# A change to a kernel

A Trainium2 kernel in raw Bass. Each change is traced through the code before it is run; then its result is given, and at the end why.

## The kernel

This version passes the check below. Parts that the changes do not touch are left out, as marked.

~~~python
from contextlib import ExitStack
import concourse.bass as bass
from concourse import mybir
F32 = mybir.dt.float32
F32R = mybir.dt.float32r
ALU = mybir.AluOpType
ACT = mybir.ActivationFunctionType
AX_X = mybir.AxisListType.X
P = 128
B, S = 4, 512
NT = S // P
H, HD = 16, 64
NP = H // 2
K = 64
NC = S // K
D = H * HD
W = NP * HD
E0, TOP0 = 16, 32
AH, AD = 16, 8
QH = 4
NQ = AH // QH
E1, F1, R1 = 4, 512, 4
NF = F1 // P
CONST = {}
def constants(np):
    cols, at = [], 0
# ... lines 27 to 39 left out
    put("slots", np.tile(np.arange(1, TOP0 + 1)[None], (P, 1)))
    low = (np.arange(E1)[None, :] < np.arange(E1)[:, None]).astype(np.float32)
    put("lower", np.tile(low.reshape(1, -1), (P, 1)))
# ... lines 43 to 52 left out
def build(nc, A, out, const_d, dbg=None):
    with ExitStack() as ctx:
        def sb(name, shape, dt=F32):
            return ctx.enter_context(nc.sbuf_tensor(name, shape, dt))
        def sem(name):
            return ctx.enter_context(nc.semaphore(name))
        bank = [ctx.enter_context(nc.psum_tensor(f"bank{n}", [P, 512], F32)) for n in range(8)]
# ... lines 60 to 69 left out
        def sb(name, shape, dt=F32):
            return first_layer.enter_context(nc.sbuf_tensor(name, shape, dt))
        PIECE = B * W
        arena = sb("arena", [P, 10 * PIECE])
        def piece(k, n=PIECE, off=0):
            return arena[:, k * PIECE + off:k * PIECE + off + n]
        def C(name):
            at, rows, width = CONST[name]
            return cst[0:rows, at:at + width]
        ident, half, half_t = C("ident"), C("half"), C("half_t")
        xn = sb("xn", [P, B * NT, P])
        st = sb("st", [P, 4, B * NT])
        xnT = sb("xnT", [P, B * S])
        xsq = piece(0).rearrange("p (t d) -> p t d", d=P)
        wq = piece(1, D)
        wk = piece(1, D, D)
        wu = piece(5, D, D)
        W1s = piece(3, NP * HD).rearrange("p (a d) -> p a d", a=NP)
        wkh, wkl, wqh, wql, wuh, wul = (sb(n, [P, D], F32R) for n in ("wkh", "wkl", "wqh", "wql", "wuh", "wul"))
        wv = piece(7, D, D)
        wo = piece(8, D).rearrange("p (a c) -> p a c", a=NP)
        wog = sb("wog", [P, NP, P])
        wqT = piece(6, D).rearrange("p (a c) -> p a c", a=NP)
        gam = sb("gam", [P, NP])
        bet = sb("bet", [P, NP])
        gamB = piece(6, D, D)
        gg = sb("gg", [P, D])
# ... lines 97 to 104 left out
        eta = sb("eta", [P, NC, 2, H])
        Wbd = sb("Wbd", [P, B, NP, P])
        Bst = sb("Bst", [2, 2, D])
        m0 = sb("m0", [P, 2, 2 * H])
        Wqo = sb("Wqo", [P, P])
        bo0 = sb("bo0", [P, 1])
        attnT = sb("attnT", [P, B * S])
# ... lines 112 to 120 left out
        AT = piece(9, PIECE // 2, PIECE // 2).rearrange("p (u w) -> p u w", u=2)
        BE = B * E0
        wg0 = sb("wg0", [P, E0])
        wgP = sb("wgP", [P, B, BE])
        bg0 = sb("bg0", [BE, 1])
        ew = [sb(f"ew{n}", [P, E0, P]) for n in range(2)] + [piece(9).rearrange("p (e o) -> p e o", e=E0)]
        eb = sb("eb", [P, 3, E0])
        b3s = sb("b3s", [P, E0 // 4])
        lgt = piece(9, S)[0:BE]
        wrk = piece(9, 2 * S, 2 * S).rearrange("p (k s) -> p k s", k=2)[0:BE]
        m8 = sb("m8", [BE, 4, 8])
        es = sb("es", [BE, 4])
        rkp = piece(5, 2 * S).rearrange("p (k s) -> p k s", k=2)[0:BE]
        rpT = sb("rpT", [P, 2, NT, BE])
        OH = piece(0, 2 * PIECE).rearrange("p (q t k) -> p q t k", q=2, t=NT)
        WP = piece(2).rearrange("p (t k) -> p t k", t=NT)
        WPT = piece(3, 4 * PIECE).rearrange("p (b g s) -> p b g s", b=B, g=E0 // 4)
# ... lines 138 to 142 left out
        def sb(name, shape, dt=F32):
            return ctx.enter_context(nc.sbuf_tensor(name, shape, dt))
        QW = QH * 32
# ... lines 146 to 191 left out
        L_ = {n: sem("L" + n) for n in N_L1}
        ld_m = sem("ld_m")
        wg_v, lg_p, lg_v, ex_a, rk_v, rT_p, rT_a = (sem(n) for n in ("wg_v", "lg_p", "lg_v", "ex_a", "rk_v", "rT_p", "rT_a"))
        oh_v, wp_g, mj_p, mj_a, sc_p, x1_v = (sem(n) for n in ("oh_v", "wp_g", "mj_p", "mj_a", "sc_p", "x1_v"))
        ld_x, ld_c, ld_w, ld_s = sem("ld_x"), sem("ld_c"), sem("ld_w"), sem("ld_s")
        ln_sq, ln_sd, ln_xn = sem("ln_sq"), sem("ln_sd"), sem("ln_xn")
# ... lines 198 to 200 left out
        prep_v, prep_g, prep_a, prep_p = sem("prep_v"), sem("prep_g"), sem("prep_a"), sem("prep_p")
        lr_p, lr_v, lr_a, eta_v = sem("lr_p"), sem("lr_v"), sem("lr_a"), sem("eta_v")
        state_v = sem("state_v")
        N_UNIT = ("pj_p", "pj_a", "z_p", "sqz_a", "ss_v", "sd_a", "s1_v", "xh_v", "t_g", "gx_v", "a_v", "c_v", "q_g", "w1_v", "s2_v", "v_g",
                  "w_v", "gw_g", "dw_p", "up_v", "zq_p", "zs_a", "sq_v", "sdq_a", "rq_v", "A_v", "at_p", "at_a", "att_p", "att_a", "xc_a", "xc_v")
        U_ = {n: sem(n) for n in N_UNIT}
        z_g, ld_e, ld_k = sem("z_g"), sem("ld_e"), sem("ld_k")
        block = ctx.enter_context(nc.Block())
        @block.sync
        def _(sp):
            sp.dma_start(x[:, :, :], A["L0_attn_hidden_states"].rearrange("b (t p) d -> p (b t) d", p=P)).then_inc(ld_x, 16)
            sp.dma_start(wk[:, :], A["L0_attn_wk"]).then_inc(ld_w, 16)
            sp.dma_start(wv[:, :], A["L0_attn_wv"]).then_inc(ld_w, 16)
            sp.dma_start(wq[:, :], A["L0_attn_wq"]).then_inc(ld_w, 16)
# ... lines 215 to 242 left out
        N_W, N_S, N_M = 6, 2 + 4 + 2 + 8, 5 + 5
# ... lines 244 to 246 left out
        def counted(n):
            return not isinstance(n, int) or n > 0
        N_2 = 9
        SCORES = {2: 1, 3: 1, 4: 1, 5: 1, 6: 1, 7: 1, 8: 1, 10: 1, 12: 1, 14: 1, 16: 1, 17: 1, 18: 1, 19: 1, 20: 1, 21: 1}
        @block.scalar
        def _(act):
            act.dma_start(cst[:, :], const_d).then_inc(ld_c, 16)
            g = A["L0_attn_gamma"].rearrange("h a d -> a (h d)")
            act.dma_start(gamB[:, :], g.broadcast_to([P, D])).then_inc(ld_s, 16)
            act.dma_start(th[:, :], A["L0_attn_theta"].rearrange("h d a -> a (h d)").broadcast_to([P, D])).then_inc(ld_s, 16)
            act.wait_ge(z_g, 1)
            for r in (0, 32):
                act.dma_start(gb2[r:r + 1, 0, :], g).then_inc(ld_s, 16)
                act.dma_start(gb2[r:r + 1, 1, :], A["L0_attn_beta"].rearrange("h a d -> a (h d)")).then_inc(ld_s, 16)
            for n in range(2):
                act.dma_start(Bst[:, n, :], A["L0_attn_b1"].rearrange("h a d -> a (h d)").broadcast_to([2, D])).then_inc(ld_s, 16)
            for hh in range(2):
                gr = A["L0_attn_gamma"].rearrange("(a h) o d -> h o a d", h=2)[hh]
                br = A["L0_attn_beta"].rearrange("(a h) o d -> h o a d", h=2)[hh]
                act.dma_start(gam[hh * 64:hh * 64 + 64, :], gr[0].rearrange("a d -> d a"), allow_slow_non_contiguous=True).then_inc(ld_s, 16)
                act.dma_start(bet[hh * 64:hh * 64 + 64, :], br[0].rearrange("a d -> d a"), allow_slow_non_contiguous=True).then_inc(ld_s, 16)
                tr = A["L0_attn_theta_bias"].rearrange("h o d -> o (h d)")
                act.dma_start(tb[hh * 64:hh * 64 + 64, :], tr.broadcast_to([64, H])).then_inc(ld_s, 16)
                act.dma_start(alpha[hh * 64:hh * 64 + 64, :], A["L0_attn_alpha"].rearrange("(k o) -> k o", o=1)).then_inc(ld_s, 16)
            act.wait_ge(ln_xn, 1)
            act.activation(xsq[:, :, :], xn[:, :, :], ACT.Square).then_inc(ln_sq, 1)
            act.wait_ge(ln_xn, 2)
            act.wait_ge(ld_c, 16)
            act.activation(st[:, 2, :], st[:, 1, :], ACT.Sqrt, bias=C("ln_eps"), scale=1.0 / P).then_inc(ln_sd, 1)
            for n in range(4):
                act.wait_ge(tr_n, n + 1)
                act.activation(xnT[:, n * 512:(n + 1) * 512], bank[n][:, :], ACT.Copy).then_inc(tr_c, 1)
            act.wait_ge(tr_c, 4)
            act.activation(xch[:, :].rearrange("p (b c) -> p b c", b=B), xnT[:, :].rearrange("p (b s) -> p b s", b=B)[:, :, 0:K], ACT.Copy).then_inc(U_["xc_a"], 1)
            act.wait_ge(lr_v, 1)
            act.activation(eta[:, :, :, :], eta[:, :, :, :], ACT.Sigmoid).then_inc(lr_a, 1)
            act.wait_ge(prep_p, 1)
            for n in range(2):
                act.activation(wqT[:, 4 * n:4 * n + 4, :], bank[5 + n][:, :], ACT.Copy).then_inc(prep_a, 1)
            act.wait_ge(prep_p, 2)
            act.activation(Wqo[:, :], bank[7][:, 0:P], ACT.Copy).then_inc(prep_a, 1)
            act.activation(bo0[:, :], bank[7][:, P:P + 1], ACT.Copy).then_inc(prep_a, 1)
            act.wait_ge(lg_v, 2)
            act.activation(rkp[:, 1, :], lgt[:, :], ACT.Exp, bias=es[:, 0:1], accum_out=es[:, 1:2]).then_inc(ex_a, 1)
            act.wait_ge(rT_p, 1)
            act.activation(rpT[:, :, :, :], bank[1][:, :].rearrange("p (k t r) -> p k t r", k=2, t=NT), ACT.Copy).then_inc(rT_a, 1)
            def evac(dst, m, n):
                act.wait_ge(U_["pj_p"], n)
                act.activation(dst, bank[2 + m % 2][:, :], ACT.Copy).then_inc(U_["pj_a"], 1)
            def tokens_of(i):
                act.activation(xch[:, :].rearrange("p (b c) -> p b c", b=B), xnT[:, :].rearrange("p (b s) -> p b s", b=B)[:, :, bass.ds(i * K, K)],
                               ACT.Copy).then_inc(U_["xc_a"], 1)
            def keys(n):
                for m in range(4):
                    evac(kT[:, 2 * m:2 * m + 2, :, :].rearrange("p a b c -> p (a b c)"), m, n + m + 1)
            keys(0)
            def chunk(i, live=True, before=True, more=True):
                j = i - 1
                def sqz_(u):
                    if live:
                        act.wait_ge(U_["z_p"], 4 * i + u + 1)
                        act.activation(sqz[:, u % 2, :], bank[u % 2][:, :], ACT.Square).then_inc(U_["sqz_a"], 1)
                def xku(u):
                    if live:
                        if u == 0 and before:
                            act.wait_ge(U_["dw_p"], 4 * i)
                        evac(XK[:, u, :], 0, 16 * i + 4 + 2 * u + 1)
                        evac(U[:, u, :], 1, 16 * i + 4 + 2 * u + 2)
                def std(u):
                    if live:
                        act.wait_ge(U_["ss_v"], 4 * i + u + 1)
                        act.activation(sm[:, u, 1, :], sm[:, u, 0, :], ACT.Sqrt, bias=C("ttt_eps"), scale=1.0 / HD).then_inc(U_["sd_a"], 1)
                def zqs(u):
                    if before:
                        act.wait_ge(U_["zq_p"], 4 * j + u + 1)
                        act.activation(sq2[:, u % 2, :], bank[6][:, :], ACT.Square).then_inc(U_["zs_a"], 1)
                def stdq(u):
                    if before:
                        act.wait_ge(U_["sq_v"], 4 * j + u + 1)
                        act.activation(rq[:, u, 1, :], rq[:, u, 0, :], ACT.Sqrt, bias=C("ttt_eps"), scale=1.0 / HD).then_inc(U_["sdq_a"], 1)
                def turned(u):
                    if before:
                        act.wait_ge(U_["at_p"], 4 * j + u + 1)
                        act.activation(AT[:, u % 2, :], bank[7][:, :], ACT.Copy).then_inc(U_["at_a"], 1)
                def att(g):
                    if before:
                        act.wait_ge(U_["att_p"], 2 * j + g + 1)
                        act.activation(attnT[:, :].rearrange("p (b s) -> p b s", b=B)[:, 2 * g:2 * g + 2, bass.ds(j * K, K)],
                                       bank[7][:, 0:P].rearrange("p (b s) -> p b s", b=2), ACT.Identity, bias=bo0[:, :]).then_inc(U_["att_a"], 1)
                sqz_(0), sqz_(1), std(0), xku(0), std(1), zqs(0), sqz_(2), stdq(0), std(2), xku(1), zqs(1), sqz_(3), stdq(1), std(3)
                xku(2), turned(0), zqs(2), stdq(2), xku(3), turned(1), att(0), zqs(3), stdq(3)
                if live:
                    for m in range(4):
                        evac(qT[:, 2 * m:2 * m + 2, :, :].rearrange("p a b c -> p (a b c)"), m, 16 * i + 12 + m + 1)
                turned(2)
                if more:
                    tokens_of(i + 1)
                turned(3), att(1)
                if more:
                    keys(16 * i + 16)
            chunk(0, before=False)
            with act.Fori(1, NC - 1) as i:
# ... lines 349 to 443 left out
        def _(dve):
            n = [0]
            def link(ins):
                n[0] += 1
                ins.then_inc(vs, 1)
                dve.wait_ge(vs, n[0])
            dve.wait_ge(ld_x, 16)
            bc = lambda t: t.unsqueeze(2).broadcast_to([P, B * NT, P])
            link(dve.tensor_reduce(st[:, 0, :], x[:, :, :], AX_X, ALU.add))
            link(dve.tensor_scalar(st[:, 3, :], st[:, 0, :], 1.0 / P, None, ALU.mult))
            dve.tensor_tensor(xn[:, :, :], x[:, :, :], bc(st[:, 3, :]), ALU.subtract).then_inc(ln_xn, 1)
            dve.wait_ge(ln_sq, 1)
            dve.tensor_reduce(st[:, 1, :], xsq[:, :, :], AX_X, ALU.add).then_inc(ln_xn, 1)
            dve.wait_ge(ln_sd, 1)
            link(dve.reciprocal(st[:, 3, :], st[:, 2, :]))
            for b in range(B):
                dve.tensor_tensor(xn[:, b * NT:(b + 1) * NT, :], xn[:, b * NT:(b + 1) * NT, :],
                                  st[:, 3, b * NT:(b + 1) * NT].unsqueeze(2).broadcast_to([P, NT, P]), ALU.mult).then_inc(ln_xn, 1)
            dve.wait_ge(ld_w, 16 * N_W)
            dve.wait_ge(ld_s, 16 * N_S)
            link(dve.tensor_tensor(th[:, :], th[:, :], wk[:, :], ALU.mult))
            dve.tensor_reduce(Th[:, :], th[:, :].rearrange("p (h c) -> p h c", h=H), AX_X, ALU.add).then_inc(prep_v, 1)
            link(dve.tensor_tensor(wu[:, :], wk[:, :], wv[:, :], ALU.subtract))
            link(dve.tensor_tensor(wu[:, :], wu[:, :], gamB[:, :], ALU.mult))
            dve.tensor_copy(wkh[:, :], wk[:, :])
            dve.tensor_copy(wqh[:, :], wq[:, :])
            link(dve.tensor_copy(wuh[:, :], wu[:, :]))
            dve.tensor_tensor(wkl[:, :], wk[:, :], wkh[:, :], ALU.subtract)
            dve.tensor_tensor(wql[:, :], wq[:, :], wqh[:, :], ALU.subtract)
            dve.tensor_tensor(wul[:, :], wu[:, :], wuh[:, :], ALU.subtract).then_inc(prep_v, 1)
            dve.wait_ge(U_["xc_a"], 1)
            dve.tensor_tensor(xcl[:, :].rearrange("p (b c) -> p b c", b=B), xnT[:, :].rearrange("p (b s) -> p b s", b=B)[:, :, 0:K],
                              xch[:, :].rearrange("p (b c) -> p b c", b=B), ALU.subtract).then_inc(U_["xc_v"], 1)
            dve.tensor_tensor(gg[:, :], gamB[:, :], gamB[:, :], ALU.mult).then_inc(prep_v, 1)
            dve.wait_ge(z_g, 2)
            link(dve.tensor_scalar(ones[:, :], ident[0:64, :], 0.0, 1.0, ALU.mult, ALU.add))
            link(dve.tensor_tensor(gb2[:, 0, :], gb2[:, 0, :], gb2[:, 1, :], ALU.mult))
            link(dve.tensor_copy(gbr[:, :], gb2[:, 0, :]))
            dve.tensor_tensor(gbr[32:33, :], gb2[32:33, 0, :], gbr[32:33, :], ALU.subtract).then_inc(prep_v, 1)
            dve.tensor_tensor(wog[:, :, :], wo[:, :, :], gam[:, :].unsqueeze(2).broadcast_to([P, NP, P]), ALU.mult).then_inc(prep_v, 1)
            link(dve.tensor_reduce(m0[:, 0, 0:NP], W1s[:, :, :], AX_X, ALU.add))
            link(dve.tensor_scalar(m0[:, 1, 0:NP], m0[:, 0, 0:NP], 1.0 / HD, None, ALU.mult))
            for b in range(B):
                for hh in range(2):
                    r = slice(hh * 64, hh * 64 + 64)
                    dve.tensor_tensor(Wbd[r, b, :, hh * 64:hh * 64 + 64], W1s[r, :, :], m0[r, 1, 0:NP].unsqueeze(2).broadcast_to([64, NP, HD]),
                                      ALU.subtract).then_inc(state_v, 1)
            b0 = Bst[:, :, :].rearrange("p g (h c) -> p (g h) c", h=H)
            dve.wait_ge(state_v, 2 * B)
            link(dve.tensor_reduce(m0[0:2, 0, :], b0, AX_X, ALU.add))
            link(dve.tensor_scalar(m0[0:2, 1, :], m0[0:2, 0, :], 1.0 / HD, None, ALU.mult))
            dve.tensor_tensor(b0, b0, m0[0:2, 1, :].unsqueeze(2).broadcast_to([2, 2 * H, HD]), ALU.subtract).then_inc(state_v, 1)
            link(dve.tensor_scalar(rate[:, :], alpha[:, :], C("token_rate"), 0.0, ALU.add, ALU.max))
            link(dve.tensor_scalar(rate[:, :], rate[:, :], 1.0 / HD, None, ALU.mult))
            dve.wait_ge(lr_p, 1)
            dve.tensor_tensor(eta[:, :, :, :].rearrange("p i g h -> p (i g) h"), bank[4][:, 0:NC * 2 * H].rearrange("p (i h) -> p i h", h=H),
                              tb[:, :].unsqueeze(1).broadcast_to([P, NC * 2, H]), ALU.add).then_inc(lr_v, 1)
            dve.wait_ge(lr_a, 1)
            dve.tensor_scalar(eta[:, :, :, :], eta[:, :, :, :], rate[:, :], None, ALU.mult).then_inc(eta_v, 1)
            dve.wait_ge(eta_v, 1)
            dve.wait_ge(ld_m, 16 * N_M)
            link(dve.memset(wgP[:, :, :], 0.0))
            for b in range(B):
                last = dve.tensor_copy(wgP[:, b, b * E0:(b + 1) * E0], wg0[:, :])
            last.then_inc(wg_v, 1)
            for j in range(4):
                r = slice(32 * j, 32 * j + 32)
                dve.tensor_copy(b3s[r, :], eb[r, 2, :].rearrange("p (g j) -> p j g", j=4)[:, j, :])
            link(dve.memset(wrk[:, 1, :], 1.0))
            dve.wait_ge(lg_p, 1)
            dve.tensor_scalar(lgt[:, :], bank[0][0:BE, :], bg0[:, :], None, ALU.add).then_inc(lg_v, 1)
            dve.wait_ge(lg_v, 1)
            for k in range(TOP0 // 8):
                left = lgt[:, :] if k == 0 else wrk[:, 0, :]
                link(dve.max(m8[:, k, :], left))
                if k == 0:
                    dve.tensor_scalar(es[:, 0:1], m8[:, 0, 0:1], -1.0, None, ALU.mult).then_inc(lg_v, 1)
                link(dve.match_replace(wrk[:, 0, :], m8[:, k, :], left, -3.0e38))
            dve.wait_ge(ex_a, 1)
            link(dve.tensor_tensor(wrk[:, 0, :], lgt[:, :], wrk[:, 0, :], ALU.not_equal))
            link(dve.tensor_tensor_scan(lgt[:, :], wrk[:, 1, :], wrk[:, 0, :], 0.0, ALU.mult, ALU.add))
            dve.tensor_tensor(rkp[:, 0, :], lgt[:, :], wrk[:, 0, :], ALU.mult).then_inc(rk_v, 1)
            link(dve.reciprocal(es[:, 2:3], es[:, 1:2]))
            dve.tensor_scalar(rkp[:, 1, :], rkp[:, 1, :], es[:, 2:3], None, ALU.mult).then_inc(rk_v, 1)
            g3 = lambda t: t.rearrange("p (h c) -> p h c", h=8)
            per = lambda t: t.unsqueeze(2).broadcast_to([P, 8, HD])
            def chunk(i, live=True, before=True, more=True):
                j = i - 1
                def Xa(u):
                    if live:
                        dve.wait_ge(U_["sqz_a"], 4 * i + u + 1)
                        dve.tensor_reduce(sm[:, u, 0, :], g3(sqz[:, u % 2, :]), AX_X, ALU.add).then_inc(U_["ss_v"], 1)
                def Xb(u):
                    if live:
                        n = 4 * i + u + 1
                        dve.wait_ge(U_["sd_a"], n)
                        dve.reciprocal(sm[:, u, 2, :], sm[:, u, 1, :]).then_inc(U_["s1_v"], 1)
                        dve.wait_ge(U_["s1_v"], n)
                        dve.tensor_tensor(g3(xh[:, u, :]), g3(bank[u % 2][:, :]), per(sm[:, u, 2, :]), ALU.mult).then_inc(U_["xh_v"], 1)
# ... lines 543 to 556 left out
                def R(u):
                    if live:
                        n = 4 * i + u + 1
                        dve.wait_ge(U_["q_g"], n)
                        dve.tensor_reduce(sm[:, u, 6, :], g3(t1[:, u, :]), AX_X, ALU.add).then_inc(U_["w1_v"], 1)
                        dve.wait_ge(U_["w1_v"], n)
                        dve.tensor_scalar(sm[:, u, 4, :], sm[:, u, 6, :], 1.0 / HD, None, ALU.mult).then_inc(U_["s2_v"], 1)
                def Wd(u):
                    if live:
                        dve.wait_ge(U_["v_g"], 4 * i + u + 1)
                        dve.wait_ge(U_["c_v"], 12 * i + 3 * u + 3)
                        dve.tensor_tensor(gw[:, u, :], gw[:, u, :], t1[:, u, :], ALU.subtract).then_inc(U_["w_v"], 1)
# ... lines 569 to 579 left out
                def Qa(u):
                    if before:
                        dve.wait_ge(U_["zs_a"], 4 * j + u + 1)
                        dve.tensor_reduce(rq[:, u, 0, :], g3(sq2[:, u % 2, :]), AX_X, ALU.add).then_inc(U_["sq_v"], 1)
                def Qb(u):
                    if before:
                        dve.wait_ge(U_["sdq_a"], 4 * j + u + 1)
                        dve.reciprocal(rq[:, u, 2, :], rq[:, u, 1, :]).then_inc(U_["rq_v"], 1)
                        dve.wait_ge(U_["rq_v"], 4 * j + u + 1)
                        dve.tensor_tensor(g3(Am[:, u % 2, :]), g3(bank[6][:, :]), per(rq[:, u, 2, :]), ALU.mult).then_inc(U_["A_v"], 1)
                Xa(0), Xa(1), Xb(0), Xb(1), Qa(0), G(0), Xa(2), Qb(0), Xb(2), Qa(1), G(1), Xa(3), Qb(1), Xb(3), R(0), Qa(2), G(2), R(1)
                Qb(2), Wd(0), Qa(3), G(3), Qb(3)
                if more:
                    dve.wait_ge(U_["xc_a"], i + 2)
                    dve.tensor_tensor(xcl[:, :].rearrange("p (b c) -> p b c", b=B), xnT[:, :].rearrange("p (b s) -> p b s", b=B)[:, :, bass.ds((i + 1) * K, K)],
                                      xch[:, :].rearrange("p (b c) -> p b c", b=B), ALU.subtract).then_inc(U_["xc_v"], 1)
                R(2), Wd(1), up(0), R(3), Wd(2), up(1), Wd(3), up(2), up(3)
            chunk(0, before=False)
# ... lines 598 to 647 left out
                def link(ins):
                    n1[0] += 1
                    ins.then_inc(L_["v1"], 1)
                    dve.wait_ge(L_["v1"], at + n1[0])
# ... lines 652 to 790 left out
        def _(pool):
            pool.memset(gb2[:, :, :], 0.0).then_inc(z_g, 1)
            pool.memset(Wbd[:, :, :, :], 0.0).then_inc(z_g, 1)
            pool.wait_ge(prep_v, 3)
            g3 = lambda t: t.rearrange("p (h c) -> p h c", h=8)
            per = lambda t: t.unsqueeze(2).broadcast_to([P, 8, HD])
            def chunk(i):
                def t(u):
                    pool.wait_ge(U_["xh_v"], 4 * i + u + 1)
                    pool.tensor_tensor(t1[:, u, :], xh[:, u, :], gg[:, 512 * (u % 2):512 * (u % 2) + 512], ALU.mult).then_inc(U_["t_g"], 1)
                def q(u):
# ... lines 802 to 821 left out
        def _(pe):
            pe.wait_ge(ld_c, 16)
            for b in range(B):
                pe.wait_ge(ln_xn, 3 + b)
                for t in range(NT):
                    last = pe.transpose(bank[b][:, t * P:(t + 1) * P], xn[:, b * NT + t, :], ident)
                last.then_inc(tr_n, 1)
            pe.wait_ge(tr_c, 4)
            pe.wait_ge(prep_v, 1)
            for i in range(NC):
                for b in range(B):
                    last = pe.matmul(bank[4][b % 2 * 64:b % 2 * 64 + 64, (i * 2 + b // 2) * H:(i * 2 + b // 2 + 1) * H],
                                     xnT[:, b * S + i * K:b * S + (i + 1) * K], Th[:, :], start=True, stop=True, skip_group_check=True)
            last.then_inc(lr_p, 1)
            pe.wait_ge(ld_w, 16 * N_W)
            pe.wait_ge(ld_s, 16 * N_S)
            for a in range(NP):
                last = pe.transpose(bank[5 + a // 4][:, a % 4 * P:(a % 4 + 1) * P], wq[:, a * P:(a + 1) * P], ident)
            last.then_inc(prep_p, 1)
            pe.wait_ge(prep_a, 2)
            for a in range(NP):
                pe.matmul(bank[7][:, 0:P], wqT[:, a, :], wo[:, a, :], start=(a == 0), stop=(a == NP - 1))
            for a in range(NP):
                last = pe.matmul(bank[7][:, P:P + 1], wo[:, a, :], bet[:, a:a + 1], start=(a == 0), stop=(a == NP - 1))
            last.then_inc(prep_p, 1)
            pe.wait_ge(wg_v, 1)
            for b in range(B):
                last = pe.matmul(bank[0][0:BE, :], wgP[:, b, :], xnT[:, b * S:(b + 1) * S], start=(b == 0), stop=(b == B - 1))
            last.then_inc(lg_p, 1)
            pe.wait_ge(rk_v, 2)
            for k in range(2):
                for t in range(NT):
                    last = pe.transpose(bank[1][:, (k * NT + t) * BE:(k * NT + t + 1) * BE], rkp[:, k, t * P:(t + 1) * P], ident[0:BE, 0:BE])
            last.then_inc(rT_p, 1)
            def mm3(to, lh, ll, rh, rl, start=True, stop=True):
                pe.matmul(to, lh, rh, start=start, stop=False, skip_group_check=True)
                pe.matmul(to, ll, rh, start=False, stop=False, skip_group_check=True)
                return pe.matmul(to, lh, rl, start=False, stop=stop, skip_group_check=True)
            def features(m, n, wh, wl):
                if counted(n):
                    pe.wait_ge(U_["pj_a"], n)
                to = bank[2 + m % 2]
                for k in range(2):
                    a = slice((2 * m + k) * P, (2 * m + k + 1) * P)
                    last = mm3(to[:, k * 256:(k + 1) * 256], wh[:, a], wl[:, a], xch[:, :], xcl[:, :])
                last.then_inc(U_["pj_p"], 1)
            pe.wait_ge(prep_v, 2)
            pe.wait_ge(U_["xc_v"], 1)
            for m in range(4):
                features(m, m - 1, wkh, wkl)
            pe.wait_ge(state_v, 2 * B + 1)
            pe.wait_ge(prep_v, 5)
            pe.wait_ge(prep_a, 4)
            def chunk(i, live=True, before=True, more=True):
                j = i - 1
                def through(u, T, to):
# ... lines 878 to 884 left out
                def Z(u):
                    if live:
                        if u == 0:
                            pe.wait_ge(U_["pj_a"], 16 * i + 4)
                        if before:
                            pe.wait_ge(U_["up_v"], 4 * i - 3 + u)
                        if counted(4 * i + u - 1):
                            pe.wait_ge(U_["xh_v"], 4 * i + u - 1)
                        through(u, kT, bank[u % 2]).then_inc(U_["z_p"], 1)
                def Zq(u):
                    if before:
                        if u == 0:
                            pe.wait_ge(U_["pj_a"], 16 * j + 16)
                            pe.wait_ge(U_["up_v"], 4 * i)
                        else:
                            pe.wait_ge(U_["A_v"], 4 * j + u)
                        through(u, qT, bank[6]).then_inc(U_["zq_p"], 1)
                def xku(u):
                    if live:
                        g, hf = u // 2, u % 2
                        xs, ws = slice(g * P, (g + 1) * P), slice(hf * 512, (hf + 1) * 512)
                        pe.wait_ge(U_["pj_a"], 16 * i + 3 + 2 * u)
                        mm3(bank[2][:, :], xch[:, xs], xcl[:, xs], wkh[:, ws], wkl[:, ws]).then_inc(U_["pj_p"], 1)
                        pe.wait_ge(U_["pj_a"], 16 * i + 4 + 2 * u)
                        pe.matmul(bank[3][:, :], ones[:, :], gbr[:, ws], start=True, stop=False, skip_group_check=True)
                        mm3(bank[3][:, :], xch[:, xs], xcl[:, xs], wuh[:, ws], wul[:, ws], start=False).then_inc(U_["pj_p"], 1)
# ... lines 911 to 933 left out
                def att(g):
                    if before:
                        pe.wait_ge(U_["at_a"], 4 * j + 2 * g + 2)
                        to = bank[7][:, 0:P]
                        for a in range(NP):
                            pe.matmul(to, wog[:, a, :], AT[:, a // 4, a % 4 * P:(a % 4 + 1) * P], start=(a == 0), stop=False, skip_group_check=True)
                        pe.matmul(to, Wqo[:, :], xnT[:, :].rearrange("p (b s) -> p b s", b=B)[:, 2 * g:2 * g + 2, bass.ds(j * K, K)],
                                  start=False, stop=True, skip_group_check=True).then_inc(U_["att_p"], 1)
                Z(0), Z(1), xku(0), Zq(0), Z(2), xku(1), Zq(1), Z(3), xku(2), turn(0), Zq(2), xku(3), turn(1), att(0), Zq(3)
                if live:
                    for m in range(4):
                        features(m, 16 * i + 11 + m, wqh, wql)
                turn(2), turn(3), att(1)
                if more:
                    pe.wait_ge(U_["xc_v"], i + 2)
                    for m in range(4):
                        features(m, 16 * i + 15 + m, wkh, wkl)
                dW(0), dW(1), dW(2), dW(3)
            chunk(0, before=False)
            with pe.Fori(1, NC - 1) as i:
                chunk(i)
# ... lines 955 to 1188 left out
_INS = ["L0_attn_hidden_states", "L0_attn_wq", "L0_attn_wk", "L0_attn_wv", "L0_attn_wo", "L0_attn_W1", "L0_attn_b1", "L0_attn_theta",
# ... lines 1190 to 1192 left out
def kernel(**inputs):
# ... lines 1194 to 1199 left out
    for name in _INS:
        a = _np.ascontiguousarray(inputs[name])
        arrays[f"in_{name}"] = a
        aps[name] = nc.dram_tensor(f"in_{name}", a.shape, _mybir.dt.from_np(a.dtype), kind="ExternalInput").ap()
    c = constants(_np)
    arrays["constants"] = c
    const_d = nc.dram_tensor("constants", c.shape, _mybir.dt.float32, kind="ExternalInput").ap()
    out = nc.dram_tensor("out_0", (B, S, P), _mybir.dt.float32, kind="ExternalOutput").ap()
# ... lines 1208 to 1211 left out
~~~

## The check

Each version is built for the chip and then run in the instruction-level simulator with its race detector on. The run must end, and the outputs must be finite and agree with the reference within bounds. A version can fail by a data race, a semaphore race, a deadlock, NaN or inf, wrong values, a read of memory that it has not written, or a refusal by the build. The simulator fills memory that was never written with NaN and refuses most reads of bytes that still belong to an earlier tile.

## Change 1, to the kernel above

~~~diff
--- before.py
+++ after.py
@@ -105,7 +105,8 @@
         eta = sb("eta", [P, NC, 2, H])
         Wbd = sb("Wbd", [P, B, NP, P])
         Bst = sb("Bst", [2, 2, D])
-        m0 = sb("m0", [P, 2, 2 * H])
+        m0 = sb("m0", [P, 2, NP])
+        mb = sb("mb", [2, 2, 2 * H])
         Wqo = sb("Wqo", [P, P])
         bo0 = sb("bo0", [P, 1])
         attnT = sb("attnT", [P, B * S])
@@ -130,7 +131,7 @@
         wrk = piece(9, 2 * S, 2 * S).rearrange("p (k s) -> p k s", k=2)[0:BE]
         m8 = sb("m8", [BE, 4, 8])
         es = sb("es", [BE, 4])
-        rkp = piece(5, 2 * S).rearrange("p (k s) -> p k s", k=2)[0:BE]
+        rkp = attnT[0:BE, 0:2 * S].rearrange("p (k s) -> p k s", k=2)
         rpT = sb("rpT", [P, 2, NT, BE])
         OH = piece(0, 2 * PIECE).rearrange("p (q t k) -> p q t k", q=2, t=NT)
         WP = piece(2).rearrange("p (t k) -> p t k", t=NT)
@@ -204,6 +205,7 @@
         N_UNIT = ("pj_p", "pj_a", "z_p", "sqz_a", "ss_v", "sd_a", "s1_v", "xh_v", "t_g", "gx_v", "a_v", "c_v", "q_g", "w1_v", "s2_v", "v_g",
                   "w_v", "gw_g", "dw_p", "up_v", "zq_p", "zs_a", "sq_v", "sdq_a", "rq_v", "A_v", "at_p", "at_a", "att_p", "att_a", "xc_a", "xc_v")
         U_ = {n: sem(n) for n in N_UNIT}
+        m0_v = sem("m0_v")
         z_g, ld_e, ld_k = sem("z_g"), sem("ld_e"), sem("ld_k")
         block = ctx.enter_context(nc.Block())
         @block.sync
@@ -254,6 +256,8 @@
             g = A["L0_attn_gamma"].rearrange("h a d -> a (h d)")
             act.dma_start(gamB[:, :], g.broadcast_to([P, D])).then_inc(ld_s, 16)
             act.dma_start(th[:, :], A["L0_attn_theta"].rearrange("h d a -> a (h d)").broadcast_to([P, D])).then_inc(ld_s, 16)
+            act.wait_ge(ln_xn, 1)
+            act.activation(xsq[:, :, :], xn[:, :, :], ACT.Square).then_inc(ln_sq, 1)
             act.wait_ge(z_g, 1)
             for r in (0, 32):
                 act.dma_start(gb2[r:r + 1, 0, :], g).then_inc(ld_s, 16)
@@ -268,8 +272,6 @@
                 tr = A["L0_attn_theta_bias"].rearrange("h o d -> o (h d)")
                 act.dma_start(tb[hh * 64:hh * 64 + 64, :], tr.broadcast_to([64, H])).then_inc(ld_s, 16)
                 act.dma_start(alpha[hh * 64:hh * 64 + 64, :], A["L0_attn_alpha"].rearrange("(k o) -> k o", o=1)).then_inc(ld_s, 16)
-            act.wait_ge(ln_xn, 1)
-            act.activation(xsq[:, :, :], xn[:, :, :], ACT.Square).then_inc(ln_sq, 1)
             act.wait_ge(ln_xn, 2)
             act.wait_ge(ld_c, 16)
             act.activation(st[:, 2, :], st[:, 1, :], ACT.Sqrt, bias=C("ln_eps"), scale=1.0 / P).then_inc(ln_sd, 1)
@@ -278,18 +280,6 @@
                 act.activation(xnT[:, n * 512:(n + 1) * 512], bank[n][:, :], ACT.Copy).then_inc(tr_c, 1)
             act.wait_ge(tr_c, 4)
             act.activation(xch[:, :].rearrange("p (b c) -> p b c", b=B), xnT[:, :].rearrange("p (b s) -> p b s", b=B)[:, :, 0:K], ACT.Copy).then_inc(U_["xc_a"], 1)
-            act.wait_ge(lr_v, 1)
-            act.activation(eta[:, :, :, :], eta[:, :, :, :], ACT.Sigmoid).then_inc(lr_a, 1)
-            act.wait_ge(prep_p, 1)
-            for n in range(2):
-                act.activation(wqT[:, 4 * n:4 * n + 4, :], bank[5 + n][:, :], ACT.Copy).then_inc(prep_a, 1)
-            act.wait_ge(prep_p, 2)
-            act.activation(Wqo[:, :], bank[7][:, 0:P], ACT.Copy).then_inc(prep_a, 1)
-            act.activation(bo0[:, :], bank[7][:, P:P + 1], ACT.Copy).then_inc(prep_a, 1)
-            act.wait_ge(lg_v, 2)
-            act.activation(rkp[:, 1, :], lgt[:, :], ACT.Exp, bias=es[:, 0:1], accum_out=es[:, 1:2]).then_inc(ex_a, 1)
-            act.wait_ge(rT_p, 1)
-            act.activation(rpT[:, :, :, :], bank[1][:, :].rearrange("p (k t r) -> p k t r", k=2, t=NT), ACT.Copy).then_inc(rT_a, 1)
             def evac(dst, m, n):
                 act.wait_ge(U_["pj_p"], n)
                 act.activation(dst, bank[2 + m % 2][:, :], ACT.Copy).then_inc(U_["pj_a"], 1)
@@ -300,6 +290,14 @@
                 for m in range(4):
                     evac(kT[:, 2 * m:2 * m + 2, :, :].rearrange("p a b c -> p (a b c)"), m, n + m + 1)
             keys(0)
+            act.wait_ge(prep_p, 1)
+            for n in range(2):
+                act.activation(wqT[:, 4 * n:4 * n + 4, :], bank[5 + n][:, :], ACT.Copy).then_inc(prep_a, 1)
+            act.wait_ge(prep_p, 2)
+            act.activation(Wqo[:, :], bank[7][:, 0:P], ACT.Copy).then_inc(prep_a, 1)
+            act.activation(bo0[:, :], bank[7][:, P:P + 1], ACT.Copy).then_inc(prep_a, 1)
+            act.wait_ge(lr_v, 1)
+            act.activation(eta[:, :, :, :], eta[:, :, :, :], ACT.Sigmoid).then_inc(lr_a, 1)
             def chunk(i, live=True, before=True, more=True):
                 j = i - 1
                 def sqz_(u):
@@ -312,6 +310,9 @@
                             act.wait_ge(U_["dw_p"], 4 * i)
                         evac(XK[:, u, :], 0, 16 * i + 4 + 2 * u + 1)
                         evac(U[:, u, :], 1, 16 * i + 4 + 2 * u + 2)
+                    if not before and u == 2:
+                        act.wait_ge(lg_v, 2)
+                        act.activation(rkp[:, 1, :], lgt[:, :], ACT.Exp, bias=es[:, 0:1], accum_out=es[:, 1:2]).then_inc(ex_a, 1)
                 def std(u):
                     if live:
                         act.wait_ge(U_["ss_v"], 4 * i + u + 1)
@@ -334,14 +335,21 @@
                         act.activation(attnT[:, :].rearrange("p (b s) -> p b s", b=B)[:, 2 * g:2 * g + 2, bass.ds(j * K, K)],
                                        bank[7][:, 0:P].rearrange("p (b s) -> p b s", b=2), ACT.Identity, bias=bo0[:, :]).then_inc(U_["att_a"], 1)
                 sqz_(0), sqz_(1), std(0), xku(0), std(1), zqs(0), sqz_(2), stdq(0), std(2), xku(1), zqs(1), sqz_(3), stdq(1), std(3)
-                xku(2), turned(0), zqs(2), stdq(2), xku(3), turned(1), att(0), zqs(3), stdq(3)
+                xku(2), turned(0), zqs(2), stdq(2), xku(3), turned(1), att(0), zqs(3)
+                if not live:
+                    stdq(3)
                 if live:
                     for m in range(4):
+                        if m == 2:
+                            stdq(3)
                         evac(qT[:, 2 * m:2 * m + 2, :, :].rearrange("p a b c -> p (a b c)"), m, 16 * i + 12 + m + 1)
                 turned(2)
                 if more:
                     tokens_of(i + 1)
                 turned(3), att(1)
+                if not before:
+                    act.wait_ge(rT_p, 1)
+                    act.activation(rpT[:, :, :, :], bank[7][:, :].rearrange("p (k t r) -> p k t r", k=2, t=NT), ACT.Copy).then_inc(rT_a, 1)
                 if more:
                     keys(16 * i + 16)
             chunk(0, before=False)
@@ -452,6 +460,12 @@
             link(dve.tensor_reduce(st[:, 0, :], x[:, :, :], AX_X, ALU.add))
             link(dve.tensor_scalar(st[:, 3, :], st[:, 0, :], 1.0 / P, None, ALU.mult))
             dve.tensor_tensor(xn[:, :, :], x[:, :, :], bc(st[:, 3, :]), ALU.subtract).then_inc(ln_xn, 1)
+            dve.memset(wrk[:, 1, :], 1.0)
+            link(dve.memset(wgP[:, :, :], 0.0))
+            dve.wait_ge(ld_w, 16 * N_W)
+            dve.tensor_copy(wkh[:, :], wk[:, :])
+            link(dve.tensor_copy(wqh[:, :], wq[:, :]))
+            dve.tensor_tensor(wkl[:, :], wk[:, :], wkh[:, :], ALU.subtract).then_inc(prep_v, 1)
             dve.wait_ge(ln_sq, 1)
             dve.tensor_reduce(st[:, 1, :], xsq[:, :, :], AX_X, ALU.add).then_inc(ln_xn, 1)
             dve.wait_ge(ln_sd, 1)
@@ -459,72 +473,67 @@
             for b in range(B):
                 dve.tensor_tensor(xn[:, b * NT:(b + 1) * NT, :], xn[:, b * NT:(b + 1) * NT, :],
                                   st[:, 3, b * NT:(b + 1) * NT].unsqueeze(2).broadcast_to([P, NT, P]), ALU.mult).then_inc(ln_xn, 1)
-            dve.wait_ge(ld_w, 16 * N_W)
+            dve.wait_ge(ld_m, 16 * N_M)
+            for b in range(B):
+                last = dve.tensor_copy(wgP[:, b, b * E0:(b + 1) * E0], wg0[:, :])
+            last.then_inc(wg_v, 1)
+            for j in range(4):
+                r = slice(32 * j, 32 * j + 32)
+                dve.tensor_copy(b3s[r, :], eb[r, 2, :].rearrange("p (g j) -> p j g", j=4)[:, j, :])
+            link(dve.tensor_reduce(m0[:, 0, 0:NP], W1s[:, :, :], AX_X, ALU.add))
+            dve.tensor_scalar(m0[:, 1, 0:NP], m0[:, 0, 0:NP], 1.0 / HD, None, ALU.mult).then_inc(m0_v, 1)
             dve.wait_ge(ld_s, 16 * N_S)
             link(dve.tensor_tensor(th[:, :], th[:, :], wk[:, :], ALU.mult))
             dve.tensor_reduce(Th[:, :], th[:, :].rearrange("p (h c) -> p h c", h=H), AX_X, ALU.add).then_inc(prep_v, 1)
-            link(dve.tensor_tensor(wu[:, :], wk[:, :], wv[:, :], ALU.subtract))
-            link(dve.tensor_tensor(wu[:, :], wu[:, :], gamB[:, :], ALU.mult))
-            dve.tensor_copy(wkh[:, :], wk[:, :])
-            dve.tensor_copy(wqh[:, :], wq[:, :])
-            link(dve.tensor_copy(wuh[:, :], wu[:, :]))
-            dve.tensor_tensor(wkl[:, :], wk[:, :], wkh[:, :], ALU.subtract)
-            dve.tensor_tensor(wql[:, :], wq[:, :], wqh[:, :], ALU.subtract)
-            dve.tensor_tensor(wul[:, :], wu[:, :], wuh[:, :], ALU.subtract).then_inc(prep_v, 1)
             dve.wait_ge(U_["xc_a"], 1)
             dve.tensor_tensor(xcl[:, :].rearrange("p (b c) -> p b c", b=B), xnT[:, :].rearrange("p (b s) -> p b s", b=B)[:, :, 0:K],
                               xch[:, :].rearrange("p (b c) -> p b c", b=B), ALU.subtract).then_inc(U_["xc_v"], 1)
-            dve.tensor_tensor(gg[:, :], gamB[:, :], gamB[:, :], ALU.mult).then_inc(prep_v, 1)
+            b0 = Bst[:, :, :].rearrange("p g (h c) -> p (g h) c", h=H)
+            link(dve.tensor_reduce(mb[:, 0, :], b0, AX_X, ALU.add))
+            link(dve.tensor_scalar(mb[:, 1, :], mb[:, 0, :], 1.0 / HD, None, ALU.mult))
+            dve.tensor_tensor(b0, b0, mb[:, 1, :].unsqueeze(2).broadcast_to([2, 2 * H, HD]), ALU.subtract).then_inc(state_v, 1)
             dve.wait_ge(z_g, 2)
+            dve.wait_ge(m0_v, 1)
+            for b in range(B):
+                dve.tensor_tensor(Wbd[0:64, b, :, 0:64], W1s[0:64, :, :], m0[0:64, 1, 0:NP].unsqueeze(2).broadcast_to([64, NP, HD]),
+                                  ALU.subtract).then_inc(state_v, 1)
+            link(dve.tensor_tensor(wu[:, :], wk[:, :], wv[:, :], ALU.subtract))
+            link(dve.tensor_tensor(wu[:, :], wu[:, :], gamB[:, :], ALU.mult))
+            link(dve.tensor_copy(wuh[:, :], wu[:, :]))
+            dve.tensor_tensor(wul[:, :], wu[:, :], wuh[:, :], ALU.subtract)
             link(dve.tensor_scalar(ones[:, :], ident[0:64, :], 0.0, 1.0, ALU.mult, ALU.add))
             link(dve.tensor_tensor(gb2[:, 0, :], gb2[:, 0, :], gb2[:, 1, :], ALU.mult))
             link(dve.tensor_copy(gbr[:, :], gb2[:, 0, :]))
             dve.tensor_tensor(gbr[32:33, :], gb2[32:33, 0, :], gbr[32:33, :], ALU.subtract).then_inc(prep_v, 1)
-            dve.tensor_tensor(wog[:, :, :], wo[:, :, :], gam[:, :].unsqueeze(2).broadcast_to([P, NP, P]), ALU.mult).then_inc(prep_v, 1)
-            link(dve.tensor_reduce(m0[:, 0, 0:NP], W1s[:, :, :], AX_X, ALU.add))
-            link(dve.tensor_scalar(m0[:, 1, 0:NP], m0[:, 0, 0:NP], 1.0 / HD, None, ALU.mult))
-            for b in range(B):
-                for hh in range(2):
-                    r = slice(hh * 64, hh * 64 + 64)
-                    dve.tensor_tensor(Wbd[r, b, :, hh * 64:hh * 64 + 64], W1s[r, :, :], m0[r, 1, 0:NP].unsqueeze(2).broadcast_to([64, NP, HD]),
-                                      ALU.subtract).then_inc(state_v, 1)
-            b0 = Bst[:, :, :].rearrange("p g (h c) -> p (g h) c", h=H)
-            dve.wait_ge(state_v, 2 * B)
-            link(dve.tensor_reduce(m0[0:2, 0, :], b0, AX_X, ALU.add))
-            link(dve.tensor_scalar(m0[0:2, 1, :], m0[0:2, 0, :], 1.0 / HD, None, ALU.mult))
-            dve.tensor_tensor(b0, b0, m0[0:2, 1, :].unsqueeze(2).broadcast_to([2, 2 * H, HD]), ALU.subtract).then_inc(state_v, 1)
             link(dve.tensor_scalar(rate[:, :], alpha[:, :], C("token_rate"), 0.0, ALU.add, ALU.max))
             link(dve.tensor_scalar(rate[:, :], rate[:, :], 1.0 / HD, None, ALU.mult))
             dve.wait_ge(lr_p, 1)
             dve.tensor_tensor(eta[:, :, :, :].rearrange("p i g h -> p (i g) h"), bank[4][:, 0:NC * 2 * H].rearrange("p (i h) -> p i h", h=H),
                               tb[:, :].unsqueeze(1).broadcast_to([P, NC * 2, H]), ALU.add).then_inc(lr_v, 1)
+            dve.tensor_tensor(wql[:, :], wq[:, :], wqh[:, :], ALU.subtract).then_inc(prep_v, 1)
             dve.wait_ge(lr_a, 1)
             dve.tensor_scalar(eta[:, :, :, :], eta[:, :, :, :], rate[:, :], None, ALU.mult).then_inc(eta_v, 1)
             dve.wait_ge(eta_v, 1)
-            dve.wait_ge(ld_m, 16 * N_M)
-            link(dve.memset(wgP[:, :, :], 0.0))
-            for b in range(B):
-                last = dve.tensor_copy(wgP[:, b, b * E0:(b + 1) * E0], wg0[:, :])
-            last.then_inc(wg_v, 1)
-            for j in range(4):
-                r = slice(32 * j, 32 * j + 32)
-                dve.tensor_copy(b3s[r, :], eb[r, 2, :].rearrange("p (g j) -> p j g", j=4)[:, j, :])
-            link(dve.memset(wrk[:, 1, :], 1.0))
-            dve.wait_ge(lg_p, 1)
-            dve.tensor_scalar(lgt[:, :], bank[0][0:BE, :], bg0[:, :], None, ALU.add).then_inc(lg_v, 1)
-            dve.wait_ge(lg_v, 1)
-            for k in range(TOP0 // 8):
-                left = lgt[:, :] if k == 0 else wrk[:, 0, :]
-                link(dve.max(m8[:, k, :], left))
-                if k == 0:
-                    dve.tensor_scalar(es[:, 0:1], m8[:, 0, 0:1], -1.0, None, ALU.mult).then_inc(lg_v, 1)
-                link(dve.match_replace(wrk[:, 0, :], m8[:, k, :], left, -3.0e38))
-            dve.wait_ge(ex_a, 1)
-            link(dve.tensor_tensor(wrk[:, 0, :], lgt[:, :], wrk[:, 0, :], ALU.not_equal))
-            link(dve.tensor_tensor_scan(lgt[:, :], wrk[:, 1, :], wrk[:, 0, :], 0.0, ALU.mult, ALU.add))
-            dve.tensor_tensor(rkp[:, 0, :], lgt[:, :], wrk[:, 0, :], ALU.mult).then_inc(rk_v, 1)
-            link(dve.reciprocal(es[:, 2:3], es[:, 1:2]))
-            dve.tensor_scalar(rkp[:, 1, :], rkp[:, 1, :], es[:, 2:3], None, ALU.mult).then_inc(rk_v, 1)
+            def choice(step):
+                if step == 0:
+                    dve.wait_ge(lg_p, 1)
+                    dve.tensor_scalar(lgt[:, :], bank[7][0:BE, :], bg0[:, :], None, ALU.add).then_inc(lg_v, 1)
+                    dve.wait_ge(lg_v, 1)
+                elif step <= TOP0 // 8:
+                    k = step - 1
+                    left = lgt[:, :] if k == 0 else wrk[:, 0, :]
+                    link(dve.max(m8[:, k, :], left))
+                    if k == 0:
+                        dve.tensor_scalar(es[:, 0:1], m8[:, 0, 0:1], -1.0, None, ALU.mult).then_inc(lg_v, 1)
+                    link(dve.match_replace(wrk[:, 0, :], m8[:, k, :], left, -3.0e38))
+                elif step == 5:
+                    dve.wait_ge(ex_a, 1)
+                    link(dve.tensor_tensor(wrk[:, 0, :], lgt[:, :], wrk[:, 0, :], ALU.not_equal))
+                    link(dve.tensor_tensor_scan(lgt[:, :], wrk[:, 1, :], wrk[:, 0, :], 0.0, ALU.mult, ALU.add))
+                else:
+                    dve.tensor_tensor(rkp[:, 0, :], lgt[:, :], wrk[:, 0, :], ALU.mult).then_inc(rk_v, 1)
+                    link(dve.reciprocal(es[:, 2:3], es[:, 1:2]))
+                    dve.tensor_scalar(rkp[:, 1, :], rkp[:, 1, :], es[:, 2:3], None, ALU.mult).then_inc(rk_v, 1)
             g3 = lambda t: t.rearrange("p (h c) -> p h c", h=8)
             per = lambda t: t.unsqueeze(2).broadcast_to([P, 8, HD])
             def chunk(i, live=True, before=True, more=True):
@@ -587,8 +596,9 @@
                         dve.reciprocal(rq[:, u, 2, :], rq[:, u, 1, :]).then_inc(U_["rq_v"], 1)
                         dve.wait_ge(U_["rq_v"], 4 * j + u + 1)
                         dve.tensor_tensor(g3(Am[:, u % 2, :]), g3(bank[6][:, :]), per(rq[:, u, 2, :]), ALU.mult).then_inc(U_["A_v"], 1)
-                Xa(0), Xa(1), Xb(0), Xb(1), Qa(0), G(0), Xa(2), Qb(0), Xb(2), Qa(1), G(1), Xa(3), Qb(1), Xb(3), R(0), Qa(2), G(2), R(1)
-                Qb(2), Wd(0), Qa(3), G(3), Qb(3)
+                step = (lambda n: None) if before else choice
+                Xa(0), Xa(1), Xb(0), Xb(1), step(0), step(1), Qa(0), G(0), Xa(2), Qb(0), Xb(2), step(2), Qa(1), G(1), Xa(3), Qb(1), Xb(3)
+                step(3), R(0), Qa(2), G(2), step(4), R(1), Qb(2), Wd(0), Qa(3), G(3), Qb(3), step(5), step(6)
                 if more:
                     dve.wait_ge(U_["xc_a"], i + 2)
                     dve.tensor_tensor(xcl[:, :].rearrange("p (b c) -> p b c", b=B), xnT[:, :].rearrange("p (b s) -> p b s", b=B)[:, :, bass.ds((i + 1) * K, K)],
@@ -791,7 +801,17 @@
         def _(pool):
             pool.memset(gb2[:, :, :], 0.0).then_inc(z_g, 1)
             pool.memset(Wbd[:, :, :, :], 0.0).then_inc(z_g, 1)
-            pool.wait_ge(prep_v, 3)
+            pool.wait_ge(m0_v, 1)
+            pool.wait_ge(z_g, 2)
+            for b in range(B):
+                pool.tensor_tensor(Wbd[64:128, b, :, 64:128], W1s[64:128, :, :], m0[64:128, 1, 0:NP].unsqueeze(2).broadcast_to([64, NP, HD]),
+                                   ALU.subtract).then_inc(prep_g, 1)
+            pool.wait_ge(prep_g, B)
+            pool.wait_ge(ld_s, 16 * N_S)
+            pool.wait_ge(ld_w, 16 * N_W)
+            pool.tensor_tensor(gg[:, :], gamB[:, :], gamB[:, :], ALU.mult).then_inc(prep_g, 1)
+            pool.tensor_tensor(wog[:, :, :], wo[:, :, :], gam[:, :].unsqueeze(2).broadcast_to([P, NP, P]), ALU.mult).then_inc(prep_g, 1)
+            pool.wait_ge(prep_g, B + 1)
             g3 = lambda t: t.rearrange("p (h c) -> p h c", h=8)
             per = lambda t: t.unsqueeze(2).broadcast_to([P, 8, HD])
             def chunk(i):
@@ -827,32 +847,12 @@
                     last = pe.transpose(bank[b][:, t * P:(t + 1) * P], xn[:, b * NT + t, :], ident)
                 last.then_inc(tr_n, 1)
             pe.wait_ge(tr_c, 4)
-            pe.wait_ge(prep_v, 1)
+            pe.wait_ge(prep_v, 2)
             for i in range(NC):
                 for b in range(B):
                     last = pe.matmul(bank[4][b % 2 * 64:b % 2 * 64 + 64, (i * 2 + b // 2) * H:(i * 2 + b // 2 + 1) * H],
                                      xnT[:, b * S + i * K:b * S + (i + 1) * K], Th[:, :], start=True, stop=True, skip_group_check=True)
             last.then_inc(lr_p, 1)
-            pe.wait_ge(ld_w, 16 * N_W)
-            pe.wait_ge(ld_s, 16 * N_S)
-            for a in range(NP):
-                last = pe.transpose(bank[5 + a // 4][:, a % 4 * P:(a % 4 + 1) * P], wq[:, a * P:(a + 1) * P], ident)
-            last.then_inc(prep_p, 1)
-            pe.wait_ge(prep_a, 2)
-            for a in range(NP):
-                pe.matmul(bank[7][:, 0:P], wqT[:, a, :], wo[:, a, :], start=(a == 0), stop=(a == NP - 1))
-            for a in range(NP):
-                last = pe.matmul(bank[7][:, P:P + 1], wo[:, a, :], bet[:, a:a + 1], start=(a == 0), stop=(a == NP - 1))
-            last.then_inc(prep_p, 1)
-            pe.wait_ge(wg_v, 1)
-            for b in range(B):
-                last = pe.matmul(bank[0][0:BE, :], wgP[:, b, :], xnT[:, b * S:(b + 1) * S], start=(b == 0), stop=(b == B - 1))
-            last.then_inc(lg_p, 1)
-            pe.wait_ge(rk_v, 2)
-            for k in range(2):
-                for t in range(NT):
-                    last = pe.transpose(bank[1][:, (k * NT + t) * BE:(k * NT + t + 1) * BE], rkp[:, k, t * P:(t + 1) * P], ident[0:BE, 0:BE])
-            last.then_inc(rT_p, 1)
             def mm3(to, lh, ll, rh, rl, start=True, stop=True):
                 pe.matmul(to, lh, rh, start=start, stop=False, skip_group_check=True)
                 pe.matmul(to, ll, rh, start=False, stop=False, skip_group_check=True)
@@ -869,9 +869,19 @@
             pe.wait_ge(U_["xc_v"], 1)
             for m in range(4):
                 features(m, m - 1, wkh, wkl)
-            pe.wait_ge(state_v, 2 * B + 1)
-            pe.wait_ge(prep_v, 5)
-            pe.wait_ge(prep_a, 4)
+            pe.wait_ge(ld_w, 16 * N_W)
+            pe.wait_ge(ld_s, 16 * N_S)
+            for a in range(NP):
+                last = pe.transpose(bank[5 + a // 4][:, a % 4 * P:(a % 4 + 1) * P], wq[:, a * P:(a + 1) * P], ident)
+            last.then_inc(prep_p, 1)
+            pe.wait_ge(prep_a, 2)
+            for a in range(NP):
+                pe.matmul(bank[7][:, 0:P], wqT[:, a, :], wo[:, a, :], start=(a == 0), stop=(a == NP - 1))
+            for a in range(NP):
+                last = pe.matmul(bank[7][:, P:P + 1], wo[:, a, :], bet[:, a:a + 1], start=(a == 0), stop=(a == NP - 1))
+            last.then_inc(prep_p, 1)
+            pe.wait_ge(state_v, B + 1)
+            pe.wait_ge(prep_g, B)
             def chunk(i, live=True, before=True, more=True):
                 j = i - 1
                 def through(u, T, to):
@@ -934,21 +944,40 @@
                 def att(g):
                     if before:
                         pe.wait_ge(U_["at_a"], 4 * j + 2 * g + 2)
+                        pe.wait_ge(prep_g, B + 2)
+                        pe.wait_ge(prep_a, 4)
                         to = bank[7][:, 0:P]
                         for a in range(NP):
                             pe.matmul(to, wog[:, a, :], AT[:, a // 4, a % 4 * P:(a % 4 + 1) * P], start=(a == 0), stop=False, skip_group_check=True)
                         pe.matmul(to, Wqo[:, :], xnT[:, :].rearrange("p (b s) -> p b s", b=B)[:, 2 * g:2 * g + 2, bass.ds(j * K, K)],
                                   start=False, stop=True, skip_group_check=True).then_inc(U_["att_p"], 1)
-                Z(0), Z(1), xku(0), Zq(0), Z(2), xku(1), Zq(1), Z(3), xku(2), turn(0), Zq(2), xku(3), turn(1), att(0), Zq(3)
+                Z(0), Z(1)
+                if not before:
+                    pe.wait_ge(prep_a, 4)
+                    pe.wait_ge(wg_v, 1)
+                    for b in range(B):
+                        last = pe.matmul(bank[7][0:BE, :], wgP[:, b, :], xnT[:, b * S:(b + 1) * S], start=(b == 0), stop=(b == B - 1))
+                    last.then_inc(lg_p, 1)
+                    pe.wait_ge(prep_v, 3)
+                xku(0), Zq(0), Z(2), xku(1), Zq(1), Z(3), xku(2), turn(0), Zq(2), xku(3), turn(1), att(0), Zq(3)
                 if live:
+                    if not before:
+                        pe.wait_ge(prep_v, 4)
                     for m in range(4):
                         features(m, 16 * i + 11 + m, wqh, wql)
                 turn(2), turn(3), att(1)
+                if not before:
+                    pe.wait_ge(rk_v, 2)
+                    for k in range(2):
+                        for t in range(NT):
+                            last = pe.transpose(bank[7][:, (k * NT + t) * BE:(k * NT + t + 1) * BE], rkp[:, k, t * P:(t + 1) * P], ident[0:BE, 0:BE])
+                    last.then_inc(rT_p, 1)
                 if more:
                     pe.wait_ge(U_["xc_v"], i + 2)
-                    for m in range(4):
+                for m in range(4):
+                    dW(m)
+                    if more:
                         features(m, 16 * i + 15 + m, wkh, wkl)
-                dW(0), dW(1), dW(2), dW(3)
             chunk(0, before=False)
             with pe.Fori(1, NC - 1) as i:
                 chunk(i)
~~~

### Trace

1. Hunks in order.
 - `m0` shrinks to `[P, 2, NP]`; `mb` `[2, 2, 2 * H]` is new.
 - `rkp` moves from arena piece 5 to `attnT[0:BE, 0:2 * S]`.
 - Semaphore `m0_v` is new.
 - ACT: `xsq` moves ahead of the `z_g` wait. The `eta`, `wqT`, `Wqo`, `bo0` work moves after `keys(0)`. `Exp` goes into `xku(2)` of chunk 0, and the `rpT` copy to that chunk's end, from bank 7. `stdq(3)` moves between the `qT` copies.
 - DVE: `wkh`, `wqh`, `wkl`, the `wgP` and `wrk` memsets go early. `Wbd` keeps only its lower half. The routing becomes `choice(step)` inside chunk 0.
 - Pool: upper half of `Wbd`, then `gg` and `wog`, on `prep_g`.
 - PE: prep after the first keys; logits and rank transposes in bank 7; `dW(m)` alternates with `features`.

2. Space: `m0` falls from 256 to 64 bytes per partition and `mb` adds 256, so growth is 64 bytes. The total cannot be formed from the printed lines.

3. Does each `prep_v` wait still name the right writer? DVE's increments are now `wkl` 1, `Th` 2, `gbr` 3, `wql` 4.
 - PE waits 2 before the `Th` matmuls and key features, which covers `wkh`, `wkl` and `Th`.
 - It waits 3 before `xku(0)`; `ones`, `wuh`, `wul` and `gbr` precede that increment on the FIFO DVE.
 - It waits 4 before the query features.
 All four increments come from one FIFO engine, so each value has one meaning. Whether an omitted line still waits for 5 is not visible.

4. `state_v` is now the `b0` centring plus B = 4 lower `Wbd` writes, 5 in all; PE waits `B + 1` = 5. `prep_g` is 4 upper `Wbd` writes, `gg` 5, `wog` 6. PE waits 4 before chunk 0 and 6 in `att`; Pool waits 5 before using `gg`. Both counts match.

5. Pool's operands: `W1s[64:128]`, `m0[64:128, 1, 0:NP]`, `Wbd`, `gamB`, `wo` and `gam` are all SBUF, so the rule that GpSimd cannot touch PSUM is kept. The Trainium skill's GPSIMD page warns that consecutive Pool instructions are not a barrier between its cores. Pool waits `z_g` 2 after its own memset and `prep_g` B+1 before reading `gg`, and each read uses the same partitions. `m0_v` 1 follows DVE's `ld_w` wait, so `W1s` is loaded; `ld_s` and `ld_w` are waited before `gg` and `wog`.

6. Does the early DVE block read unwritten bytes? `wkh`, `wqh` follow `ld_w`; `wkl` follows the link on `wqh`, which completes after `wkh`. `wgP` is zeroed under a link, and its copies follow `ld_m`. `mb[:, 0, :]` is written under a link before it is scaled, and `mb[:, 1, :]` before it is subtracted. `wuh` follows two linked `wu` writes. Nothing here is read too early.

7. Bank 7 in chunk 0. `Wqo` and `bo0` are read by ACT, `prep_a` 3 and 4; PE waits `prep_a` 4 before the logits. DVE reads after `lg_p`. PE's rank transposes wait `rk_v` 2, which follows that DVE read. ACT copies `rpT` after `rT_p`.
 Can chunk 1's turn or `att` overwrite bank 7 during that copy? `Z(0)` of chunk 1 waits `pj_a` 16·1+4 = 20. Copies 17 to 20 are `keys(16)`, queued on ACT after the `rpT` copy, so it is complete.
 Bank 4: DVE's `eta` read precedes `rk_v` 2, which PE waits before `dW(0)`, even if the omitted `dW` uses that bank.

8. Is `rkp` in `attnT` safe? It covers columns 0 to 1023 of partitions 0 to 63. `att` writes only when `before`, so from chunk 1, on ACT after its own `rT_p` wait. PE's reads are then done. `Exp` writes half 1, DVE waits `ex_a`, scales it and increments `rk_v`. The move is ordered.

9. `lgt` is piece 9 elements 0 to 511; `wrk` is 1024 to 2047, exactly `AT`'s bytes. ACT first writes `AT` in `turned(0)` of chunk 1, after waiting `rT_p`, which follows `rk_v` 2 and hence `wrk`'s last read. The scan overwrites `lgt` only after `ex_a`, so `Exp` has read it.

10. `choice` steps: 0 adds the bias; 1 to 4 give k = 0 to 3, all of `TOP0 // 8` = 4; 5 and 6 finish. Links keep each max, replace and scan ordered. Later chunks get the empty lambda, so the Python counter behind `vs` is not used in the loop.

11. Deadlock in chunk 0? ACT stops at `lg_v` 2 in `xku(2)`; DVE gives it in step 1 after `Xb(1)`, needing `std(1)`, which ACT has issued. DVE stops at `ex_a` in step 5; ACT has reached `Exp` without needing step 5. PE stops at `rk_v` 2, after all query features, whose copies ACT can do. ACT then stops at `rT_p`, but `tokens_of(1)` is already issued, so DVE's `xc_a` 2 can arrive. PE then gets `xc_v` 2. No cycle closes.
 Middle trip i = 3: `stdq(3)` waits for `Qa(3)`, which DVE reaches without the later `qT` copies as far as printed; query feature m = 2 needs `pj_a` 61, the first query copy, before `stdq(3)`. With `live` false, the last trip calls `stdq(3)` directly.

12. `dW(m)` then `features(m)`: for i = 0 the feature waits are `pj_a` 15, 16, 17, 18, and 16 are given before the keys. `up(0)` needs the first `dW`, now issued earlier. DVE reaches `Wd(1)` before `up(0)`. The alternation adds no circular wait in the printed code; the body of `dW` is left out.

13. Arena aliasing. `kT` is now filled while `wk`, `wq`, `wv` and `gamB` are still to be read, and ACT may square into `sqz` while Pool reads `wo` for `wog`, since PE waits only `prep_g` 4. The places of `kT`, `sqz`, `xh`, `XK`, `U` are in left-out lines. If one shared `wo`'s bytes, nothing printed would order it; the printed lines show no such overlap.

14. Similarly, the loads behind `ld_m` are issued in left-out lines, so a wait there cannot be checked. `xsq` before the `gb2` loads only delays `ld_s`; DVE reaches `ln_xn` 1 without `ld_s`.

15. Weighing: every printed handoff closes. The riskiest printed access is chunk 1's reuse of bank 7 after `rpT`, closed by `pe.wait_ge(U_["pj_a"], 16 * i + 4)`. The remaining doubt is an arena overlap, which would be a data race. The forecast is a pass.

Verdict before the run: it passes the check (chance of passing: 64 in 100).

### Result

The version passed the check.

## Why change 1 passed

A near version failed with a data race:

~~~text
RaceCondition: Serialization hazard (Pool instruction with Q7 core 0 reading SBUF partitions 64-79 then Pool instruction with Q7 core 4 reading SBUF partitions 64-79): the earlier instruction is Pool instruction #11 and engine Pool is only synchronized with Pool instructions through #6 when the current instruction issues; two Q7 cores both reading, or both writing, the same 16 SBUF partitions at the same time can corrupt data and hang the Pool engine (seen on trn2 hardware). Make the Pool engine wait for the earlier instruction's completion before it issues the current one.
Earlier instruction:
[cut]
~~~

From that version to this one:

~~~diff
--- before.py
+++ after.py
@@ -281,12 +281,4 @@
             act.wait_ge(tr_c, 4)
             act.activation(xch[:, :].rearrange("p (b c) -> p b c", b=B), xnT[:, :].rearrange("p (b s) -> p b s", b=B)[:, :, 0:K], ACT.Copy).then_inc(U_["xc_a"], 1)
-            act.wait_ge(lr_v, 1)
-            act.activation(eta[:, :, :, :], eta[:, :, :, :], ACT.Sigmoid).then_inc(lr_a, 1)
-            act.wait_ge(prep_p, 1)
-            for n in range(2):
-                act.activation(wqT[:, 4 * n:4 * n + 4, :], bank[5 + n][:, :], ACT.Copy).then_inc(prep_a, 1)
-            act.wait_ge(prep_p, 2)
-            act.activation(Wqo[:, :], bank[7][:, 0:P], ACT.Copy).then_inc(prep_a, 1)
-            act.activation(bo0[:, :], bank[7][:, P:P + 1], ACT.Copy).then_inc(prep_a, 1)
             def evac(dst, m, n):
                 act.wait_ge(U_["pj_p"], n)
@@ -299,4 +291,12 @@
                     evac(kT[:, 2 * m:2 * m + 2, :, :].rearrange("p a b c -> p (a b c)"), m, n + m + 1)
             keys(0)
+            act.wait_ge(prep_p, 1)
+            for n in range(2):
+                act.activation(wqT[:, 4 * n:4 * n + 4, :], bank[5 + n][:, :], ACT.Copy).then_inc(prep_a, 1)
+            act.wait_ge(prep_p, 2)
+            act.activation(Wqo[:, :], bank[7][:, 0:P], ACT.Copy).then_inc(prep_a, 1)
+            act.activation(bo0[:, :], bank[7][:, P:P + 1], ACT.Copy).then_inc(prep_a, 1)
+            act.wait_ge(lr_v, 1)
+            act.activation(eta[:, :, :, :], eta[:, :, :, :], ACT.Sigmoid).then_inc(lr_a, 1)
             def chunk(i, live=True, before=True, more=True):
                 j = i - 1
@@ -807,4 +807,5 @@
                 pool.tensor_tensor(Wbd[64:128, b, :, 64:128], W1s[64:128, :, :], m0[64:128, 1, 0:NP].unsqueeze(2).broadcast_to([64, NP, HD]),
                                    ALU.subtract).then_inc(prep_g, 1)
+            pool.wait_ge(prep_g, B)
             pool.wait_ge(ld_s, 16 * N_S)
             pool.wait_ge(ld_w, 16 * N_W)
@@ -953,4 +954,5 @@
                 Z(0), Z(1)
                 if not before:
+                    pe.wait_ge(prep_a, 4)
                     pe.wait_ge(wg_v, 1)
                     for b in range(B):
~~~

It passes. The near version broke on the Pool queue. Its four `Wbd[64:128, b, :, 64:128]` subtractions have operands that start at partition 64, so their Q7 core 0 reads partitions 64-79. The next compute instruction, `pool.tensor_tensor(gg[:, :], gamB[:, :], gamB[:, :], ALU.mult)`, starts at partition 0, so its core 4 reads 64-79. No bytes need be shared for this to be a hazard. The rule comes from the message: two cores both reading, or both writing, the same 16 partitions at once can corrupt data and hang the engine. The Trainium skill's GPSIMD page adds that consecutive Pool instructions are no barrier between the cores.

`pool.wait_ge(prep_g, B)` keeps it right: `B` is 4, each subtraction increments `prep_g` once, so all four have completed before `gg` issues. The near version lacked this line, the only Pool line that differs, and had only waits on `ld_s` and `ld_w`, which say nothing about the subtractions. Its message has core 0 and then core 4 reading 64-79, with Pool synchronized only through #6. The pair is a subtraction, the only printed Pool work that starts at partition 64, and `gg`, the first to start at partition 0 after it; the cut message does not show which of the four subtractions. The earlier `pool.wait_ge(z_g, 2)` separates the two memsets from the subtractions, and `gg` and `wog` both start at partition 0. A run on a chip is not shown.

The trace in hindsight. The forecast was right. Step 5 dealt with Pool, but never named `pool.wait_ge(prep_g, B)`, the line that removes the reported race. Its words "each read uses the same partitions" are false of the queue as a whole: the `Wbd` subtractions read partitions 64-127, while `gg` reads 0-127, so the core serving 64-79 changes from 0 to 4. The other recounts hold: `prep_g` 4, 5 and 6, `state_v` 5, and `pj_a` 61 at i = 3. Steps 3, 12, 13 and 14 leaned on left-out lines. The pass settles, for the simulator's check, the doubts about a further `prep_v` wait, `dW`, the arena overlap and the `ld_m` loads.

To carry over. When work moved to Pool mixes operands starting at partition 64 with operands starting at partition 0, check that Pool waits for the earlier instruction's completion in between, even where the two share no data.
